# A change to a kernel

A Trainium2 kernel in Tile for eight cores. Each change is traced through the code before it is run; then its result is given, and at the end why.

## The inputs

From the reference program:

~~~python
kernel_name = 'mk_prb_d1_jaxref_r4_92fa31'
~~~

The reference program's inputs, by name, type and shape, before any split over the cores:

~~~text
L0_attn_x: bfloat16 [2, 1024, 512]
L0_attn_Wq: bfloat16 [512, 512]
L0_attn_Wk: bfloat16 [512, 512]
L0_attn_Wv: bfloat16 [512, 512]
L0_attn_Wo: bfloat16 [512, 512]
L0_ffn_router_weight: bfloat16 [8, 512]
L0_ffn_e_score_correction_bias: bfloat16 [8]
L0_ffn_gate_w: bfloat16 [8, 352, 512]
L0_ffn_up_w: bfloat16 [8, 352, 512]
L0_ffn_down_w: bfloat16 [8, 512, 352]
L0_ffn_shared_gate_w: bfloat16 [704, 512]
L0_ffn_shared_up_w: bfloat16 [704, 512]
L0_ffn_shared_down_w: bfloat16 [512, 704]
~~~

## The kernel

This version passes the check below.

~~~python
import concourse.bass as bass
from concourse import masks, mybir
BF = mybir.dt.bfloat16
F32 = mybir.dt.float32
ALU = mybir.AluOpType
ACTF = mybir.ActivationFunctionType
AX = mybir.AxisListType
GROUPS = [list(range(8))]
T = 1024
NT = 8
D = 512
KB = 4
E = 8
IE = 88
IS = 176
FH = E * IE + IS
NF = 7
HD = 32
def input_shard_spec():
    q = ("core_b", "hbm")
    return {
        "L0_attn_x": ("core_a", None, None),
        "L0_attn_Wq": (q, None),
        "L0_attn_Wk": (q, None),
        "L0_attn_Wv": (q, None),
        "L0_attn_Wo": (None, q),
        "L0_ffn_gate_w": (None, q, None),
        "L0_ffn_up_w": (None, q, None),
        "L0_ffn_down_w": (None, None, q),
        "L0_ffn_shared_gate_w": (q, None),
        "L0_ffn_shared_up_w": (q, None),
        "L0_ffn_shared_down_w": (None, q),
    }
def frows(t):
    return min(128, FH - 128 * t)
def kernel(tc, ins, outs):
    nc = tc.nc
    out = outs[0]
    x = ins["L0_attn_x"][0]
    cwD = nc.dram_tensor("cw_bounce", [E, T], BF)
    from contextlib import ExitStack
    with ExitStack() as st:
        cst = st.enter_context(tc.sbuf_pool(name="cst", bufs=1))
        big = st.enter_context(tc.sbuf_pool(name="big", bufs=1))
        wk = st.enter_context(tc.sbuf_pool(name="wk", bufs=3))
        pp = st.enter_context(tc.sbuf_pool(name="pp", bufs=4))
        ps = st.enter_context(tc.psum_pool(name="ps", bufs=1))
        def mm(shape, dt=F32, name="mm"):
            return ps.tile(shape, dt, name=name, tag="mm", bufs=4)
        def sp(shape, name="sp"):
            return ps.tile(shape, F32, name=name, tag="sp", bufs=2)
        xs = big.tile([128, NT, D], BF, name="xs")
        xv = x.rearrange("(t p) f -> p t f", p=128)
        for i in range(4):
            nc.sync.dma_start(out=xs[:, 2 * i:2 * i + 2, :], in_=xv[:, 2 * i:2 * i + 2, :])
        wT = big.tile([128, 3, KB, 128], BF, name="wT")
        for i, n in enumerate(("Wq", "Wk", "Wv")):
            nc.sync.dma_start_transpose(out=wT[:, i], in_=ins["L0_attn_" + n][:, :])
        seed = cst.tile([128, 1], F32, name="seed")
        nc.vector.memset(seed[:], 0.0)
        nc.scalar.activation(seed[:], seed[:], ACTF.Exp)
        rw = cst.tile([E, D], BF, name="rw")
        nc.scalar.dma_start(out=rw[:], in_=ins["L0_ffn_router_weight"][:, :])
        bias_b = cst.tile([128, E], BF, name="bias_b")
        nc.scalar.dma_start(out=bias_b[:], in_=ins["L0_ffn_e_score_correction_bias"][:].partition_broadcast(128))
        guT = big.tile([128, 2, KB, FH], BF, name="guT")
        for c0 in (0, E * IE // 2):
            for i, name in enumerate(("gate_w", "up_w")):
                flat = ins["L0_ffn_" + name][:, :, :].rearrange("e i d -> (e i) d")
                c1 = c0 + E * IE // 2
                nc.sync.dma_start_transpose(out=guT[:, i, :, c0:c1], in_=flat[c0:c1, :])
        for i, name in enumerate(("gate_w", "up_w")):
            nc.sync.dma_start_transpose(out=guT[:, i, :, E * IE:FH], in_=ins["L0_ffn_shared_" + name][:, :])
        woT = big.tile([128, D], BF, name="woT")
        nc.sync.dma_start_transpose(out=woT[:].unsqueeze(1), in_=ins["L0_attn_Wo"][:, :])
        dn = big.tile([128, KB, 128 * NF], BF, name="dn")
        dT = big.tile([128, NF, D], BF, name="dT")
        dw = ins["L0_ffn_down_w"]
        nc.gpsimd.memset(dn[:, :, FH:128 * NF], 0.0)
        for b in range(KB):
            nc.sync.dma_start(
                out=dn[:, b, 0:E * IE].rearrange("p (e j) -> p e j", e=E),
                in_=dw[:, 128 * b:128 * b + 128, :].rearrange("e p j -> p e j"))
        nc.sync.dma_start(out=dn[:, :, E * IE:FH],
                          in_=ins["L0_ffn_shared_down_w"][:, :].rearrange("(b p) f -> p b f", p=128))
        def down_weights():
            for b in range(KB):
                nc.sync.dma_start_transpose(out=dT[:, :, 128 * b:128 * b + 128], in_=dn[:, b, :])
        ident = cst.tile([128, 128], BF, name="ident")
        masks.make_identity(nc, ident[:])
        mhalf = cst.tile([128, NT], F32, name="mhalf")
        nc.gpsimd.memset(mhalf[:], -0.5)
        ident4 = cst.tile([128, 128], BF, name="ident4")
        nc.gpsimd.tensor_scalar(out=ident4[:], in0=ident[:], scalar1=0.25, scalar2=None, op0=ALU.mult)
        mA = cst.tile([128, 4, 128], BF, name="mA")
        mB = cst.tile([128, 32], BF, name="mB")
        i32 = cst.tile([128, 32], BF, name="i32")
        def build_masks():
            nc.gpsimd.memset(mA[:].rearrange("p a b -> p (a b)").bitcast(F32), 0.0)
            nc.gpsimd.memset(mB[:], -30000.0)
            for g in range(4):
                r = slice(32 * g, 32 * g + 32)
                nc.gpsimd.affine_select(out=mB[r, :], in_=mB[r, :], pattern=[[1, 32]], compare_op=ALU.is_ge,
                                        fill=0.0, base=0, channel_multiplier=-1)
            with nc.allow_low_precision("sums of a one and zeros"):
                nc.vector.tensor_reduce(out=i32[:], in_=ident[:].rearrange("p (g c) -> p c g", g=4), axis=AX.X,
                                        op=ALU.add)
            for b in range(4):
                nc.vector.tensor_copy(mA[:, b, 32 * b:32 * b + 31], i32[:, 1:32])
                if b > 0:
                    nc.vector.tensor_copy(mA[:, b, 0:32 * b], i32[:, 0:1].broadcast_to([128, 32 * b]))
        qT = big.tile([128, T], BF, name="qT")
        kT = big.tile([128, T], BF, name="kT")
        vS = big.tile([128, NT, 128], BF, name="vS")
        PT = [big.tile([128, 4 * t + 4, 128], BF, name=f"PT{t}") for t in range(NT)]
        rdx = [cst.tile([128, 4, HD], BF, name=f"rdx{t}") for t in range(NT)]
        order = tc.manual_schedule(engines={mybir.EngineType.PE, mybir.EngineType.Pool, mybir.EngineType.DVE,
                                           mybir.EngineType.Activation, mybir.EngineType.SP})
        st.enter_context(order)
        rwT = cst.tile([128, KB, E], BF, name="rwT")
        def warm(n):
            pt = mm([128, 128], F32, "warm")
            for i in range(n):
                nc.tensor.matmul(pt[:], lhsT=ident[:], rhs=ident[:], start=True, stop=True)
        def router_weights():
            pt = mm([128, KB, E], BF, "pt")
            for k in range(KB):
                nc.tensor.transpose(pt[:, k, :], rw[:, 128 * k:128 * k + 128], ident[0:E, 0:E])
            nc.scalar.copy(rwT[:], pt[:])
        xnT = big.tile([128, KB, T], BF, name="xnT")
        mv = cst.tile([128, NT, 2], F32, name="mv")
        rstd = cst.tile([128, NT], F32, name="rstd")
        lg = mm([128, NT, E], F32, "lg")
        stt = cst.tile([128, NT, 6], F32, name="stt")
        xn = big.tile([128, NT, D], BF, name="xn")
        nmn = cst.tile([128, NT], F32, name="nmn")
        junk = [cst.tile([128, D], BF, name=f"junk{i}") for i in range(2)]
        RD = D ** -0.5
        def stats(t):
            nc.vector.bn_stats(stt[:, t, :], xs[:, t, :])
            nc.vector.bn_aggr(mv[:, t, :], stt[:, t, :])
        def stats_act(t):
            nc.scalar.activation(junk[0][:], xs[:, t, :], ACTF.Identity, scale=-RD / D, accum_out=nmn[:, t:t + 1])
            nc.scalar.activation(junk[1][:], xs[:, t, :], ACTF.Square, scale=RD, bias=nmn[:, t:t + 1],
                                 accum_out=mv[:, t, 1:2])
        def mean_act(t):
            nc.gpsimd.tensor_scalar(out=mv[:, t, 0:1], in0=nmn[:, t:t + 1], scalar1=-1.0 / RD, scalar2=None,
                                    op0=ALU.mult)
        def ln_rstd(a, b):
            ts = slice(a, b)
            nc.gpsimd.tensor_scalar(out=rstd[:, ts], in0=mv[:, ts, 1], scalar1=1e-5, scalar2=None, op0=ALU.add)
            nc.gpsimd.tensor_tensor(rstd[:, ts], rstd[:, ts], mhalf[:, ts], ALU.pow)
        def norm(t):
            nc.vector.tensor_scalar(out=xn[:, t, :], in0=xs[:, t, :], scalar1=mv[:, t, 0:1], scalar2=rstd[:, t:t + 1],
                                    op0=ALU.subtract, op1=ALU.mult)
        def xn_trans(t, evac=nc.scalar.copy):
            pt = mm([128, KB, 128], BF, "pt")
            for k in range(KB):
                nc.tensor.transpose(pt[:, k, :], xn[:, t, 128 * k:128 * k + 128], ident[:])
            evac(xnT[:, :, 128 * t:128 * t + 128], pt[:])
        part_qk, part_v = {}, {}
        def proj_qk(j):
            n, c = j // 2, 256 * (j % 2)
            if j % 2 == 0:
                part_qk[n] = [sp([128, 2, 512], "qk")[:, 0, :] if n == 0 else mm([128, 512], F32, "qk")
                              for _ in range(2)]
            for i in range(2):
                for k in range(KB):
                    nc.tensor.matmul(part_qk[n][i][:, c:c + 256], lhsT=wT[:, i, k, :],
                                     rhs=xnT[:, k, 256 * j:256 * j + 256], start=(k == 0), stop=(k == KB - 1))
        def evac_q(n):
            nc.scalar.mul(qT[:, 512 * n:512 * n + 512], part_qk[n][0], HD ** -0.5)
        def evac_k(n):
            nc.vector.tensor_copy(kT[:, 512 * n:512 * n + 512], part_qk[n][1])
        def proj_v(j, evac=nc.scalar.copy):
            n = j // 2
            if j % 2 == 0:
                part_v[n] = mm([128, 4, 128], F32, "vp")
            vp = part_v[n]
            for t in (2 * j, 2 * j + 1):
                for k in range(KB):
                    nc.tensor.matmul(vp[:, t % 4, :], lhsT=xnT[:, k, 128 * t:128 * t + 128],
                                     rhs=wT[:, 2, k, :], start=(k == 0), stop=(k == KB - 1))
            if j % 2:
                evac(vS[:, 4 * n:4 * n + 4, :], vp[:])
        def router(t):
            for k in range(KB):
                nc.tensor.matmul(lg[:, t, :], lhsT=xnT[:, k, 128 * t:128 * t + 128], rhs=rwT[:, k, :],
                                 start=(k == 0), stop=(k == KB - 1))
        gtie = cst.tile([128, NT, 4], F32, name="gtie")
        etie = cst.tile([128, NT, E], F32, name="etie")
        ezer = cst.tile([128, NT, E], F32, name="ezer")
        CWB = big.tile([128, NF - 1, T], BF, name="CWB")
        def tie_breaks():
            nc.gpsimd.iota(etie[:], pattern=[[0, NT], [1, E]], base=0, channel_multiplier=0,
                           allow_small_or_imprecise_dtypes=True)
            nc.gpsimd.tensor_scalar(out=gtie[:], in0=etie[:, :, 0:4], scalar1=-2.0 ** -22, scalar2=None, op0=ALU.mult)
            nc.gpsimd.tensor_scalar(out=ezer[:], in0=etie[:], scalar1=-1e-30, scalar2=None, op0=ALU.mult)
            nc.gpsimd.tensor_scalar(out=etie[:], in0=etie[:], scalar1=-2.0 ** -22, scalar2=1.0, op0=ALU.mult, op1=ALU.add)
            nc.gpsimd.memset(CWB[64:128, 5, :].bitcast(F32), 1.001937866210938)
        def choose(n):
            for _ in range(n):
                next(routing[0], None)
        soft, dens, turned = {}, [], {}
        def turn(qt, hs):
            Ph = turned.pop((qt, hs))
            for i, h in enumerate(hs):
                pt = mm([128, NT, 128], BF, "turn")
                for j in range(qt + 1):
                    nc.tensor.transpose(pt[:, j, :], Ph[:, i, 128 * j:128 * j + 128], ident[:])
                (nc.scalar.copy if i == 0 else nc.vector.tensor_copy)(
                    PT[qt][:, (qt + 1) * h:(qt + 1) * (h + 1), :], pt[:, 0:qt + 1, :])
        def invert():
            while dens:
                o, den = dens.pop(0)
                rd = wk.tile([128, 4], F32, name="rd")
                nc.vector.reciprocal(rd[:], den[:])
                nc.vector.tensor_copy(o[:], rd[:].unsqueeze(2).broadcast_to([128, 4, HD]))
        def scores(qt, hs):
            w = 128 * (qt + 1)
            qs = slice(128 * qt, 128 * qt + 128)
            if hs[0] == 0:
                soft[qt] = wk.tile([128, 4], F32, name="nm", bufs=4), wk.tile([128, 4], F32, name="den", bufs=4)
            nm, den = soft[qt]
            P = pp.tile([128, 2048], BF, name="P", bufs=5)
            Ph = P[:, 0:len(hs) * w].rearrange("p (h k) -> p h k", k=w)
            s = [sp([128, 2, 512], "sc") for _ in range(2)]
            row = {h: slice(32 * h, 32 * h + 32) for h in hs}
            n = len(hs) // 2
            if n == 2:
                sh = {h: s[h // 2][:, h % 2, 0:w] for h in hs}
            else:
                sh = {h: s[i][:].rearrange("p a b -> p (a b)")[:, 0:w] for i, h in enumerate(hs)}
            for c in range(0, w, 512):
                c2 = min(c + 512, w)
                for h in hs:
                    nc.tensor.matmul(sh[h][:, c:c2], lhsT=qT[row[h], qs], rhs=kT[row[h], c:c2],
                                     start=True, stop=c2 < w, tile_position=(32 * h, 0))
            for b in range(4):
                for h in hs:
                    c = w - 128 + 32 * b
                    nc.tensor.matmul(sh[h][:, c:c + 32], lhsT=mA[row[h], b, :], rhs=mB[row[h], :],
                                     start=False, stop=b == 3, tile_position=(32 * h, 0))
            for a in range(2):
                h = hs[n * a]
                nc.vector.tensor_reduce(out=nm[:, h:h + n], in_=s[a][:, :, 0:w] if n == 2 else sh[h], axis=AX.X,
                                        op=ALU.max, negate=True)
            choose(2)
            flush()
            def exps(a):
                for i in range(n * a, n * a + n):
                    h = hs[i]
                    nc.scalar.activation(Ph[:, i, :], sh[h], ACTF.Exp, bias=nm[:, h:h + 1],
                                         accum_out=den[:, h:h + 1])
            def close():
                if (qt, hs[0]) < (NT - 2, 2):
                    nc.sync.dma_start_transpose(out=PT[qt][:, hs[0] * (qt + 1):(hs[-1] + 1) * (qt + 1), :],
                                                in_=P[:, 0:len(hs) * w])
                else:
                    turned[qt, hs] = Ph
                if hs[-1] == 3:
                    dens.append((rdx[qt], den))
            return [lambda: exps(0), lambda: exps(1), close]
        R3 = [128, NT, E]
        cw = cst.tile([128, E, NT], BF, name="cw")
        def route():
            score = cst.tile(R3, F32, name="score")
            nc.scalar.activation(score[:], lg[:], ACTF.Tanh, scale=0.5)
            nc.vector.tensor_scalar(out=score[:], in0=score[:], scalar1=0.5, scalar2=0.5, op0=ALU.mult, op1=ALU.add)
            yield
            sfc = cst.tile(R3, F32, name="sfc")
            nc.vector.tensor_tensor(sfc[:], score[:], bias_b[:].unsqueeze(1).broadcast_to(R3), ALU.add)
            yield
            sft = cst.tile(R3, F32, name="sft")
            nc.vector.tensor_tensor(sft[:], sfc[:], etie[:], ALU.mult)
            yield
            def top2(v, n, nm):
                sh = [128, NT, n]
                m1 = wk.tile([128, NT], F32, name=nm + "m1")
                nc.vector.tensor_reduce(out=m1[:], in_=v[:], axis=AX.X, op=ALU.max)
                yield
                o1 = wk.tile(sh, F32, name=nm + "o1")
                nc.vector.tensor_tensor(o1[:], v[:], m1[:].unsqueeze(2).broadcast_to(sh), ALU.is_equal)
                yield
                nc.vector.scalar_tensor_tensor(out=o1[:], in0=o1[:], scalar=-3e38, in1=v[:], op0=ALU.mult, op1=ALU.add)
                yield
                m2 = wk.tile([128, NT], F32, name=nm + "m2")
                nc.vector.tensor_reduce(out=m2[:], in_=o1[:], axis=AX.X, op=ALU.max)
                yield
                sl = wk.tile(sh, F32, name=nm + "s")
                nc.vector.tensor_tensor(sl[:], v[:], m2[:].unsqueeze(2).broadcast_to(sh), ALU.is_ge)
                yield
                return sl
            gsum = cst.tile([128, NT, 4], F32, name="gsum")
            sv = sfc[:].rearrange("p t (g s) -> p t g s", s=2)
            nc.vector.tensor_tensor(gsum[:], sv[:, :, :, 0], sv[:, :, :, 1], ALU.add)
            yield
            gab = cst.tile([128, NT, 4], F32, name="gab")
            nc.vector.scalar_tensor_tensor(out=gab[:], in0=gsum[:], scalar=-1.0, in1=gsum[:], op0=ALU.mult, op1=ALU.max)
            yield
            nc.vector.tensor_tensor(gab[:], gab[:], gtie[:], ALU.mult)
            yield
            nc.vector.tensor_tensor(gsum[:], gsum[:], gab[:], ALU.add)
            yield
            gsel = yield from top2(gsum, 4, "g")
            msk = cst.tile(R3, F32, name="msk")
            nc.vector.tensor_tensor(msk[:].rearrange("p t (g s) -> p t g s", s=2),
                                    sft[:].rearrange("p t (g s) -> p t g s", s=2),
                                    gsel[:].unsqueeze(3).broadcast_to([128, NT, 4, 2]), ALU.mult)
            yield
            nc.vector.tensor_tensor(msk[:], msk[:], ezer[:], ALU.add)
            yield
            esel = yield from top2(msk, E, "e")
            wsel = cst.tile(R3, F32, name="wsel")
            nc.vector.tensor_tensor(wsel[:], score[:], esel[:], ALU.mult)
            yield
            wsum = cst.tile([128, NT], F32, name="wsum")
            nc.vector.tensor_reduce(out=wsum[:], in_=wsel[:], axis=AX.X, op=ALU.add)
            yield
            nc.vector.tensor_scalar(out=wsum[:], in0=wsum[:], scalar1=1e-20, scalar2=None, op0=ALU.add)
            yield
            wrec = cst.tile([128, NT], F32, name="wrec")
            nc.vector.reciprocal(wrec[:], wsum[:])
            yield
            nc.vector.scalar_tensor_tensor(out=cw[:].rearrange("p e t -> p t e"), in0=wsel[:], scalar=2.5,
                                           in1=wrec[:].unsqueeze(2).broadcast_to(R3), op0=ALU.mult, op1=ALU.mult)
            yield
        def spread_weights():
            pt = mm([64, 128], BF, "ptc")
            nc.tensor.transpose(pt[:], cw[:].rearrange("p e t -> p (e t)"), ident[:])
            cwT = cst.tile([64, 128], BF, name="cwT")
            nc.scalar.copy(cwT[:], pt[:])
            nc.sync.dma_start(out=cwD.rearrange("e (t p) -> (e t) p", p=128), in_=cwT[:])
            for t in range(NF - 1):
                f = 128 * t
                while f < min(128 * t + 128, E * IE):
                    e = f // IE
                    f2 = min((e + 1) * IE, 128 * t + 128)
                    nc.sync.dma_start(out=CWB[f - 128 * t:f2 - 128 * t, t, :],
                                      in_=cwD[e:e + 1, :].broadcast_to([f2 - f, T]))
                    f = f2
        oTs = {}
        def pv(blk):
            po = mm([128, 256], F32, "po")
            for half in range(2):
                qt = 2 * blk + half
                for j in range(qt + 1):
                    for h in range(4):
                        nc.tensor.matmul(po[32 * h:32 * h + 32, 128 * half:128 * half + 128],
                                         lhsT=vS[:, j, 32 * h:32 * h + 32], rhs=PT[qt][:, (qt + 1) * h + j, :],
                                         start=j == 0, stop=j == qt, tile_position=(0, 32 * h))
            pr = mm([128, 256], BF, "pr")
            for half in range(2):
                nc.tensor.transpose(pr[:, 128 * half:128 * half + 128],
                                    rdx[2 * blk + half][:].rearrange("p h d -> p (h d)"), ident[:])
            rdT = wk.tile([128, 256], BF, name="rdT", bufs=2)
            nc.scalar.copy(rdT[:], pr[:])
            oT = oTs[blk] = wk.tile([128, 256], BF, name="oT", bufs=4)
            nc.vector.tensor_tensor(oT[:], po[:], rdT[:], ALU.mult)
        hT = big.tile([128, NF, T], BF, name="hT")
        up = [(t, n) for n in range(2) for t in range(NF)]
        halves, deferred = {}, []
        def flush():
            while deferred:
                deferred.pop(0)()
                choose(2)
        def product(i, which):
            t, n = up[i]
            r = frows(t)
            o = mm([128, 512], F32, "gu")
            for k in range(KB):
                nc.tensor.matmul(o[0:r, :], lhsT=guT[:, which, k, 128 * t:128 * t + r],
                                 rhs=xnT[:, k, 512 * n:512 * n + 512], start=(k == 0), stop=(k == KB - 1))
            return r, o
        def gate(i):
            r, g = product(i, 0)
            th = wk.tile([128, 512], F32, name="th", bufs=3)
            nc.scalar.activation(th[0:r, :], g[0:r, :], ACTF.Tanh, scale=0.5)
            a = halves[i] = wk.tile([128, 512], BF, name="sil", bufs=6)
            deferred.append(lambda: nc.vector.scalar_tensor_tensor(
                out=a[0:r, :], in0=th[0:r, :], scalar=1.0, in1=g[0:r, :], op0=ALU.add, op1=ALU.mult))
        def hidden(i, pool):
            t, n = up[i]
            cs = slice(512 * n, 512 * n + 512)
            r, u = product(i, 1)
            a = halves.pop(i)
            if pool:
                b = wk.tile([128, 512], BF, name="ub", bufs=6)
                nc.scalar.mul(b[0:r, :], u[0:r, :], 0.5)
                nc.gpsimd.tensor_tensor(hT[0:r, t, cs], a[0:r, :], b[0:r, :], ALU.mult)
            else:
                nc.vector.scalar_tensor_tensor(out=hT[0:r, t, cs], in0=a[0:r, :], scalar=0.5, in1=u[0:r, :],
                                               op0=ALU.mult, op1=ALU.mult)
        def weigh(n):
            for tw, cs in unweighted[:n]:
                nc.gpsimd.tensor_tensor(hT[:, tw, cs], hT[:, tw, cs], CWB[:, tw, cs], ALU.mult)
                unweighted.remove((tw, cs))
        ET = mybir.EngineType
        build_masks()
        warm(44)
        for t in (1, 3):
            stats_act(t)
        stats(0)
        ln_rstd(0, 1)
        stats(2)
        mean_act(1)
        ln_rstd(1, 3)
        stats(4)
        norm(0)
        norm(1)
        norm(2)
        mean_act(3)
        ln_rstd(3, 5)
        stats(5)
        ln_rstd(5, 6)
        norm(3)
        stats(7)
        norm(4)
        stats(6)
        ln_rstd(6, 8)
        norm(5)
        xn_trans(0)
        warm(4)
        xn_trans(1)
        warm(4)
        xn_trans(2)
        proj_qk(0)
        xn_trans(3)
        router_weights()
        proj_v(0)
        xn_trans(4)
        norm(6)
        norm(7)
        proj_qk(1)
        xn_trans(5)
        evac_q(0)
        evac_k(0)
        proj_v(1)
        tie_breaks()
        for t in range(4):
            router(t)
        steps = [(qt, (0, 1, 2, 3)) for qt in range(4)]
        steps += [(qt, hs) for qt in range(4, NT) for hs in ((0, 1), (2, 3))]
        steps = iter(steps)
        unweighted, pending = [], []
        def later(n):
            for _ in range(n):
                if pending:
                    pending.pop(0)()
        def softmax():
            later(3)
            pending.extend(scores(*next(steps)))
            invert()
        def up_gate(i):
            flush()
            gate(i)
            later(2)
        def up_hidden(i):
            flush()
            hidden(i, i < 12)
            later(2)
            if up[i][0] < NF - 1:
                unweighted.append((up[i][0], slice(512 * up[i][1], 512 * up[i][1] + 512)))
        routing = [iter(())]
        softmax()
        xn_trans(6, nc.vector.tensor_copy)
        xn_trans(7)
        up_gate(0)
        for t in range(4, NT):
            router(t)
        routing[0] = route()
        choose(2)
        up_hidden(0)
        choose(1)
        softmax()
        up_gate(1)
        choose(1)
        proj_v(2)
        proj_v(3)
        up_hidden(1)
        choose(1)
        proj_qk(2)
        softmax()
        proj_qk(3)
        evac_q(1)
        evac_k(1)
        for k in range(4, 2 * len(up)):
            i = k // 2
            if k % 2 == 0:
                up_gate(i)
            else:
                up_hidden(i)
                if i > 4:
                    weigh(2 if i > 6 else 1)
            if k in (6, 10, 13, 16, 19, 23, 27):
                softmax()
            else:
                choose(3)
            if k == 9:
                choose(99)
                spread_weights()
            if k == 14:
                down_weights()
            if k in (12, 21):
                pv(0 if k == 12 else 1)
        later(3)
        weigh(len(unweighted))
        ychs = {}
        YS = 288
        sums = {}
        def down(tt, first=0, last=NF):
            if first > 0:
                parts = sums[tt]
            elif tt < NT - 1:
                y = mm([128, D], F32, "y")
                parts = [(y[:], slice(0, D))]
            else:
                y = [sp([128, 2, 512], "y") for _ in range(2)]
                parts = [(y[0][:, 0, 0:YS], slice(0, YS)), (y[1][:, 0, 0:D - YS], slice(YS, D))]
            sums[tt] = parts
            for t in range(first, last):
                r = frows(t)
                for o, cs in parts:
                    nc.tensor.matmul(o, lhsT=hT[0:r, t, 128 * tt:128 * tt + 128], rhs=dT[0:r, t, cs],
                                     start=(t == 0), stop=False)
            if tt == NT - 1 and last == NF:
                for o, cs in parts:
                    nc.tensor.matmul(o, lhsT=ident4[:], rhs=xs[:, tt, cs], start=False, stop=False)
        def project(tt):
            parts = sums.pop(tt)
            ych = ychs[tt] = wk.tile([128, D], BF, name="ych", bufs=6)
            half = tt % 2
            for i, (y, cs) in enumerate(parts):
                nc.tensor.matmul(y, lhsT=oTs[tt // 2][:, 128 * half:128 * half + 128], rhs=woT[:, cs],
                                 start=False, stop=True)
                if len(parts) == 1:
                    nc.vector.scalar_tensor_tensor(out=ych[:], in0=xs[:, tt, :], scalar=0.25, in1=y,
                                                   op0=ALU.mult, op1=ALU.add)
                elif i == 0:
                    nc.vector.tensor_copy(ych[:, cs], y)
                else:
                    nc.scalar.copy(ych[:, cs], y)
        recvs = [xn[:, tt, :].rearrange("p (r f) -> p r f", r=8) for tt in range(NT)]
        dnf = dn[:].rearrange("p b f -> p (b f)")
        fins = [v.rearrange("p (b r f) -> p b r f", b=2, r=8)
                for v in [dnf[:, 1024 * i:1024 * i + 1024] for i in range(3)] + [CWB[:, i, :] for i in range(5)]]
        def send(i, dst, src, **pattern):
            inc = cc.remote_dma_broadcast_einops(dst, src, remote_sem=cc.sems[i], **pattern)
            cc.wait_inc(cc.sems[i], inc, acquire=[dst])
        def scatter(tt):
            send(2 * tt, recvs[tt], ychs[tt][:], rearrange="R p (S f) -> S p R f")
        def gather(tt):
            red = wk.tile([128, 2, 64], BF, name="red", bufs=2)
            rv = recvs[tt].rearrange("p (b r) f -> p b r f", b=2)
            t2 = wk.tile([128, 2, 2, 64], F32, name="t2", bufs=2)
            eng = nc.gpsimd if tt < 4 else nc.vector
            eng.tensor_tensor(t2[:], rv[:, :, 0:2], rv[:, :, 2:4], ALU.add)
            eng.tensor_tensor(red[:], t2[:, :, 0], t2[:, :, 1], ALU.add)
            send(2 * tt + 1, fins[tt], red[:], repeat="R p b f -> S p b R f")
        def store(tt):
            nc.sync.dma_start(out=out[:, 128 * tt:128 * tt + 128].rearrange("b p f -> p b f"),
                              in_=fins[tt].rearrange("p b r f -> p b (r f)"))
        flush()
        invert()
        down(0)
        project(0)
        st.enter_context(tc.manual_schedule(engines={ET.PE, ET.DVE, ET.Activation}))
        cc = st.enter_context(tc.collective(
            replica_groups=GROUPS, sems=2 * NT, shared_outs=recvs + fins))
        scatter(0)
        def finish(tt):
            gather(tt)
            store(tt)
        def tile(tt, before=None):
            down(tt)
            project(tt)
            if before is not None:
                finish(before)
            scatter(tt)
        pv(2)
        tile(1)
        turn(6, (2, 3))
        softmax()
        later(3)
        tile(2, 0)
        down(3, 0, 5)
        turn(7, (0, 1))
        down(3, 5)
        project(3)
        finish(1)
        scatter(3)
        softmax()
        later(3)
        invert()
        tile(4, 2)
        finish(3)
        tile(5)
        finish(4)
        turn(7, (2, 3))
        down(6)
        finish(5)
        pv(3)
        down(7, 0, 4)
        project(6)
        scatter(6)
        down(7, 4)
        project(7)
        scatter(7)
        finish(6)
        finish(7)
~~~

## The check

Each version is built for the chip and then run in the instruction-level simulator with its race detector on. The run must end, and the outputs must be finite and agree with the reference within bounds. A version can fail by a data race, a semaphore race, a deadlock, NaN or inf, wrong values, a read of memory that it has not written, or a refusal by the build. The simulator fills memory that was never written with NaN and refuses most reads of bytes that still belong to an earlier tile. Tile gives a tile its slot at its first write; tiles of one tag take their slots in the order in which the code first writes them, while other ready work may be reordered; a deadlock over slots is found when the kernel is built.

## Change 1, to the kernel above

~~~diff
--- before.py
+++ after.py
@@ -90,6 +90,8 @@
         masks.make_identity(nc, ident[:])
         mhalf = cst.tile([128, NT], F32, name="mhalf")
         nc.gpsimd.memset(mhalf[:], -0.5)
+        mone = cst.tile([128, NT], F32, name="mone")
+        nc.gpsimd.memset(mone[:], -1.0)
         ident4 = cst.tile([128, 128], BF, name="ident4")
         nc.gpsimd.tensor_scalar(out=ident4[:], in0=ident[:], scalar1=0.25, scalar2=None, op0=ALU.mult)
         mA = cst.tile([128, 4, 128], BF, name="mA")
@@ -266,64 +268,67 @@
         def route():
             score = cst.tile(R3, F32, name="score")
             nc.scalar.activation(score[:], lg[:], ACTF.Tanh, scale=0.5)
-            nc.vector.tensor_scalar(out=score[:], in0=score[:], scalar1=0.5, scalar2=0.5, op0=ALU.mult, op1=ALU.add)
+            nc.gpsimd.tensor_scalar(out=score[:], in0=score[:], scalar1=0.5, scalar2=0.5, op0=ALU.mult, op1=ALU.add)
             yield
             sfc = cst.tile(R3, F32, name="sfc")
-            nc.vector.tensor_tensor(sfc[:], score[:], bias_b[:].unsqueeze(1).broadcast_to(R3), ALU.add)
+            nc.gpsimd.tensor_tensor(sfc[:], score[:], bias_b[:].unsqueeze(1).broadcast_to(R3), ALU.add)
             yield
             sft = cst.tile(R3, F32, name="sft")
-            nc.vector.tensor_tensor(sft[:], sfc[:], etie[:], ALU.mult)
+            nc.gpsimd.tensor_tensor(sft[:], sfc[:], etie[:], ALU.mult)
             yield
             def top2(v, n, nm):
                 sh = [128, NT, n]
                 m1 = wk.tile([128, NT], F32, name=nm + "m1")
-                nc.vector.tensor_reduce(out=m1[:], in_=v[:], axis=AX.X, op=ALU.max)
+                nc.gpsimd.tensor_reduce(out=m1[:], in_=v[:], axis=AX.X, op=ALU.max)
                 yield
                 o1 = wk.tile(sh, F32, name=nm + "o1")
-                nc.vector.tensor_tensor(o1[:], v[:], m1[:].unsqueeze(2).broadcast_to(sh), ALU.is_equal)
+                nc.gpsimd.tensor_tensor(o1[:], v[:], m1[:].unsqueeze(2).broadcast_to(sh), ALU.is_equal)
                 yield
-                nc.vector.scalar_tensor_tensor(out=o1[:], in0=o1[:], scalar=-3e38, in1=v[:], op0=ALU.mult, op1=ALU.add)
+                nc.gpsimd.tensor_scalar(out=o1[:], in0=o1[:], scalar1=-3e38, scalar2=None, op0=ALU.mult)
+                nc.gpsimd.tensor_tensor(o1[:], o1[:], v[:], ALU.add)
                 yield
                 m2 = wk.tile([128, NT], F32, name=nm + "m2")
-                nc.vector.tensor_reduce(out=m2[:], in_=o1[:], axis=AX.X, op=ALU.max)
+                nc.gpsimd.tensor_reduce(out=m2[:], in_=o1[:], axis=AX.X, op=ALU.max)
                 yield
                 sl = wk.tile(sh, F32, name=nm + "s")
-                nc.vector.tensor_tensor(sl[:], v[:], m2[:].unsqueeze(2).broadcast_to(sh), ALU.is_ge)
+                nc.gpsimd.tensor_tensor(sl[:], v[:], m2[:].unsqueeze(2).broadcast_to(sh), ALU.is_ge)
                 yield
                 return sl
             gsum = cst.tile([128, NT, 4], F32, name="gsum")
             sv = sfc[:].rearrange("p t (g s) -> p t g s", s=2)
-            nc.vector.tensor_tensor(gsum[:], sv[:, :, :, 0], sv[:, :, :, 1], ALU.add)
+            nc.gpsimd.tensor_tensor(gsum[:], sv[:, :, :, 0], sv[:, :, :, 1], ALU.add)
             yield
             gab = cst.tile([128, NT, 4], F32, name="gab")
-            nc.vector.scalar_tensor_tensor(out=gab[:], in0=gsum[:], scalar=-1.0, in1=gsum[:], op0=ALU.mult, op1=ALU.max)
-            yield
-            nc.vector.tensor_tensor(gab[:], gab[:], gtie[:], ALU.mult)
-            yield
-            nc.vector.tensor_tensor(gsum[:], gsum[:], gab[:], ALU.add)
+            nc.gpsimd.tensor_scalar(out=gab[:], in0=gsum[:], scalar1=-1.0, scalar2=None, op0=ALU.mult)
+            nc.gpsimd.tensor_tensor(gab[:], gab[:], gsum[:], ALU.max)
+            yield
+            nc.gpsimd.tensor_tensor(gab[:], gab[:], gtie[:], ALU.mult)
+            yield
+            nc.gpsimd.tensor_tensor(gsum[:], gsum[:], gab[:], ALU.add)
             yield
             gsel = yield from top2(gsum, 4, "g")
             msk = cst.tile(R3, F32, name="msk")
-            nc.vector.tensor_tensor(msk[:].rearrange("p t (g s) -> p t g s", s=2),
+            nc.gpsimd.tensor_tensor(msk[:].rearrange("p t (g s) -> p t g s", s=2),
                                     sft[:].rearrange("p t (g s) -> p t g s", s=2),
                                     gsel[:].unsqueeze(3).broadcast_to([128, NT, 4, 2]), ALU.mult)
             yield
-            nc.vector.tensor_tensor(msk[:], msk[:], ezer[:], ALU.add)
+            nc.gpsimd.tensor_tensor(msk[:], msk[:], ezer[:], ALU.add)
             yield
             esel = yield from top2(msk, E, "e")
             wsel = cst.tile(R3, F32, name="wsel")
-            nc.vector.tensor_tensor(wsel[:], score[:], esel[:], ALU.mult)
+            nc.gpsimd.tensor_tensor(wsel[:], score[:], esel[:], ALU.mult)
             yield
             wsum = cst.tile([128, NT], F32, name="wsum")
-            nc.vector.tensor_reduce(out=wsum[:], in_=wsel[:], axis=AX.X, op=ALU.add)
-            yield
-            nc.vector.tensor_scalar(out=wsum[:], in0=wsum[:], scalar1=1e-20, scalar2=None, op0=ALU.add)
+            nc.gpsimd.tensor_reduce(out=wsum[:], in_=wsel[:], axis=AX.X, op=ALU.add)
+            yield
+            nc.gpsimd.tensor_scalar(out=wsum[:], in0=wsum[:], scalar1=1e-20, scalar2=None, op0=ALU.add)
             yield
             wrec = cst.tile([128, NT], F32, name="wrec")
-            nc.vector.reciprocal(wrec[:], wsum[:])
-            yield
-            nc.vector.scalar_tensor_tensor(out=cw[:].rearrange("p e t -> p t e"), in0=wsel[:], scalar=2.5,
-                                           in1=wrec[:].unsqueeze(2).broadcast_to(R3), op0=ALU.mult, op1=ALU.mult)
+            nc.gpsimd.tensor_tensor(wrec[:], wsum[:], mone[:], ALU.pow)
+            yield
+            nc.gpsimd.tensor_scalar(out=wrec[:], in0=wrec[:], scalar1=2.5, scalar2=None, op0=ALU.mult)
+            nc.gpsimd.tensor_tensor(cw[:].rearrange("p e t -> p t e"), wsel[:],
+                                    wrec[:].unsqueeze(2).broadcast_to(R3), ALU.mult)
             yield
         def spread_weights():
             pt = mm([64, 128], BF, "ptc")
@@ -469,7 +474,7 @@
         for t in range(4, NT):
             router(t)
         routing[0] = route()
-        choose(2)
+        choose(99)
         up_hidden(0)
         choose(1)
         softmax()
~~~

### Trace

1. Hunks in order.
   - Setup adds `mone`, a [128, 8] F32 tile in `cst`, with a Pool memset to -1.0.
   - `route()`: every `nc.vector` call becomes `nc.gpsimd`. This covers five `tensor_reduce` executions: two in each of the two `top2` calls, and one for `wsum`.
   - Three `scalar_tensor_tensor` sites are each split into a `tensor_scalar` and a `tensor_tensor`, on `o1`, `gab` and `wrec`/`cw`. The reciprocal becomes `pow` with `mone`.
   - `choose(2)` after the second router loop becomes `choose(99)`. No PSUM tag, DMA or explicit semaphore is added.

2. Can Pool reach every operand? The only PSUM operand in `route()` is `lg`, read by `nc.scalar.activation(score[:], lg[:], ACTF.Tanh, scale=0.5)`, which stays on ScalarE. The rest are `cst` or `wk` tiles in SBUF, among them `score`, `bias_b`, `etie`, `gtie`, `ezer`, `gsum`, `msk`, `wsel`, `cw`. The Trainium skill's PSUM page forbids GpSimd any PSUM access, and no new operand breaks that.

3. Are the operations legal on Pool? `mult`, `add` and `pow` already appear there, for example `nc.gpsimd.tensor_tensor(rstd[:, ts], rstd[:, ts], mhalf[:, ts], ALU.pow)`. New on Pool are `max`, `is_equal` and `is_ge` in `tensor_tensor`, and `tensor_reduce` along `AX.X`.
   - The Trainium skill's GPSIMD page recommends VectorE for free-axis reductions, and for elementwise work because of speed. It does not say whether a free-axis reduction is refused on Pool.
   - The forms are plain FP32: `[128, 8, 4]` or `[128, 8, 8]` reduced to `[128, 8]`. No printed line shows a refusal, and none shows Pool accepting this reduction either. This remains the open risk.

4. Shapes. `sv[:, :, :, 0]` is [128, 8, 4] with element step 2, matching `gsum`. In `msk`, all three operands are [128, 8, 4, 2], with `gsel` broadcast by step 0. `wrec` broadcasts [128, 8] to [128, 8, 8]. The output `cw[:].rearrange("p e t -> p t e")` has the same shape with swapped free steps. Each access takes its partitions from dim 0, so every Q7 core stays on its own 16 partitions.

5. Does the split arithmetic agree?
   - `o1` is 1 or 0 after `is_equal`. Multiplied by -3e38 it is -3e38 or -0; adding `v` gives -3e38 at the maximum and `v` elsewhere. Both are finite in FP32 (limit about 3.4e38), as in the fused form.
   - `gab` is -gsum, then max(-gsum, gsum), which is |gsum|. The in-place read and write have identical element positions.
   - `cw` was (wsel·2.5)·wrec and is now wsel·(wrec·2.5). That can differ by FP32 rounding before the BF16 store.

6. Can `pow` yield NaN or inf? Scores are 0.5·tanh+0.5, so not negative beyond rounding. `esel` picks two of eight, and `wsum` has 1e-20 added. A positive base to -1 is finite even at 1e-20, namely 1e20. `mone` is filled over all [128, 8] before use. This is the reciprocal, with small rounding at most.

7. Do top-two decisions change? The bias add, tie multiplies and group sums are the same FP32 operations; the skill's GPSIMD page says the ordinary elementwise path computes in fp32. Maximum reductions select an input value, so `is_equal` still finds it. `msk` still adds `ezer`, from 0 down to -7e-30, so ties among masked zeros stay broken.

8. Does `choose(99)` read anything not yet written? Before it, `tie_breaks()` writes `etie`, `gtie` and `ezer` on Pool. `router(0..3)` runs after `tie_breaks`, and `router(4..7)` runs just before `routing[0] = route()`. Those last routers read `xnT` columns from `xn_trans(6)` and `xn_trans(7)`, also emitted earlier. All eight slices of `lg` thus precede Tanh. `bias_b` has its DMA in setup.

9. Does the generator finish in 99 steps? Four group steps, three opening steps, two `top2` runs of five yields each, two mask steps and five closing steps make 24 yields. `choose` uses `next(routing[0], None)`, so the excess is harmless, as are the later `choose(1)`, `choose(2)` and `choose(3)` calls. At k == 9, `choose(99)` is empty, and `spread_weights()` reads a completed `cw`.

10. Could emitting all Pool work here deadlock? Pool now has the route chain before `up_hidden(0)`'s product. That chain waits on ACT's Tanh, which waits on the PE routers, all emitted earlier. Nothing in it needs `up_hidden(0)` or a later softmax. Conversely `up_hidden(0)` uses a fresh `ub` (6 slots) and `hT`, waiting only on earlier Pool work. No cycle forms.

11. Slots. `gm1`, `go1`, `gm2`, `gs` and their `e` counterparts are distinct names, each allocated once with `bufs=3`. `lg` occupies one of four `mm` slots, and its last read is the Tanh at the same program point as before, since `choose(2)` already emitted that first step. PSUM release order therefore does not move. `mone` adds 32 data bytes per partition plus any padding, a small growth.

12. Pool-to-Pool ordering: does the two-instruction form race, as in `o1[:], o1[:], v[:]`? The skill's GPSIMD page warns of stale reads across cores where consecutive Pool instructions read another core's partitions. Here every read is of the same partition. Tile also tracks the RAW and WAW dependencies by access history and emits any needed wait. Cross-engine edges include ACT to Pool through `score`, and Pool to PE through `cw` at `nc.tensor.transpose(pt[:], cw[:]...`. Both are ordinary tile accesses and get semaphores.

13. Low precision: the `wsum` add reduction outputs F32, and the only BF16 output is `cw`, an elementwise multiply as before. No guarded BF16 accumulation is introduced.

14. Weighing. Ordering, slots, numerics and initialisation close. The riskiest new access is `nc.gpsimd.tensor_reduce(out=m1[:], in_=v[:], axis=AX.X, op=ALU.max)`, whose operands are all SBUF FP32 written by earlier Pool work; its acceptance on Pool is not shown by any line. If it fails, a build refusal comes first. On the printed lines the forecast is a pass, with that refusal as the substantial alternative.

Verdict before the run: it passes the check (chance of passing: 56 in 100).

### Result

The version was refused by the build.

~~~text
AssertionError: tensor_tensor on nc.gpsimd: max with in0 dt.float32, in1 dt.float32 and out dt.float32 has no Pool-engine datapath: with a floating-point out the Pool engine runs only pow, or add, subtract and mult on floating-point inputs (neuron-cc: NCC_IBIR766 "the Pool engine only supports pow/add/subtract/mult for float TensorTensor", or NCC_IXCG966 / NCC_IXCG083 when in0 is a 32- or 64-bit integer); use nc.vector.tensor_tensor
~~~

## Trying a fix

The message refuses `max` in a Pool `tensor_tensor` with in0, in1 and out all float32: with a floating-point output Pool runs only pow, add, subtract and mult. The line is `nc.gpsimd.tensor_tensor(gab[:], gab[:], gsum[:], ALU.max)`, reached before `top2` first runs. Change 1 set it off by splitting the fused VectorE form and putting its `max` on Pool. The same slip stands twice in `top2`, with `is_equal` into `o1` and `is_ge` into `sl`. The repair tried here gives these three operations to VectorE and leaves the surrounding mult and add work on Pool. The two max reductions, not yet reached, likely lack a Pool form too, so they join the comparisons that consume them. The `wsum` reduction carries a similar doubt, but its sum can stay on Pool as pairwise adds, which the message permits.

~~~diff
--- before.py
+++ after.py
@@ -280,8 +280,8 @@
                 sh = [128, NT, n]
                 m1 = wk.tile([128, NT], F32, name=nm + "m1")
-                nc.gpsimd.tensor_reduce(out=m1[:], in_=v[:], axis=AX.X, op=ALU.max)
+                nc.vector.tensor_reduce(out=m1[:], in_=v[:], axis=AX.X, op=ALU.max)
                 yield
                 o1 = wk.tile(sh, F32, name=nm + "o1")
-                nc.gpsimd.tensor_tensor(o1[:], v[:], m1[:].unsqueeze(2).broadcast_to(sh), ALU.is_equal)
+                nc.vector.tensor_tensor(o1[:], v[:], m1[:].unsqueeze(2).broadcast_to(sh), ALU.is_equal)
                 yield
                 nc.gpsimd.tensor_scalar(out=o1[:], in0=o1[:], scalar1=-3e38, scalar2=None, op0=ALU.mult)
@@ -289,8 +289,8 @@
                 yield
                 m2 = wk.tile([128, NT], F32, name=nm + "m2")
-                nc.gpsimd.tensor_reduce(out=m2[:], in_=o1[:], axis=AX.X, op=ALU.max)
+                nc.vector.tensor_reduce(out=m2[:], in_=o1[:], axis=AX.X, op=ALU.max)
                 yield
                 sl = wk.tile(sh, F32, name=nm + "s")
-                nc.gpsimd.tensor_tensor(sl[:], v[:], m2[:].unsqueeze(2).broadcast_to(sh), ALU.is_ge)
+                nc.vector.tensor_tensor(sl[:], v[:], m2[:].unsqueeze(2).broadcast_to(sh), ALU.is_ge)
                 yield
                 return sl
@@ -301,5 +301,5 @@
             gab = cst.tile([128, NT, 4], F32, name="gab")
             nc.gpsimd.tensor_scalar(out=gab[:], in0=gsum[:], scalar1=-1.0, scalar2=None, op0=ALU.mult)
-            nc.gpsimd.tensor_tensor(gab[:], gab[:], gsum[:], ALU.max)
+            nc.vector.tensor_tensor(gab[:], gab[:], gsum[:], ALU.max)
             yield
             nc.gpsimd.tensor_tensor(gab[:], gab[:], gtie[:], ALU.mult)
@@ -320,5 +320,8 @@
             yield
             wsum = cst.tile([128, NT], F32, name="wsum")
-            nc.gpsimd.tensor_reduce(out=wsum[:], in_=wsel[:], axis=AX.X, op=ALU.add)
+            wpair = cst.tile([128, NT, 4], F32, name="wpair")
+            nc.gpsimd.tensor_tensor(wpair[:], wsel[:, :, 0:4], wsel[:, :, 4:8], ALU.add)
+            nc.gpsimd.tensor_tensor(wpair[:, :, 0:2], wpair[:, :, 0:2], wpair[:, :, 2:4], ALU.add)
+            nc.gpsimd.tensor_tensor(wsum[:], wpair[:, :, 0], wpair[:, :, 1], ALU.add)
             yield
             nc.gpsimd.tensor_scalar(out=wsum[:], in0=wsum[:], scalar1=1e-20, scalar2=None, op0=ALU.add)
~~~

Every Pool `tensor_tensor` left in `route()` is add, mult or pow, and no reduction stays there. `wpair` adds 128 data bytes per partition; only two terms per token are selected, so the addition order leaves the sum unchanged. The chain now alternates between Pool and VectorE, but its inputs all come from earlier code and Tile adds the waits, so no cycle forms. SBUF space and an unseen rule on another Pool form remain the risks, both small. Chance of passing: 87 in 100.

The patched version passed the check.

The patched version passed; it was not run on a chip. The patch cures the fault for the check: no `max`, `is_equal` or `is_ge` remains in a Pool `tensor_tensor`. It gives up part of the move, since five printed lines return to VectorE. The try guessed that Pool lacks the max reductions. No run tested that or the `wpair` adds alone, so neither is shown to be needed. The code shows no other place to mend.

## Why change 1 failed

The deciding rule comes from the build's message: on Pool, a `tensor_tensor` with floating-point inputs and a floating-point output is accepted or refused by its ALU operation. SBUF operands and matching shapes do not settle it. Before the change, `nc.vector` protected these lines: the absolute value of `gsum` and both `top2` comparisons ran there. The message's rule covers the comparisons too, whose outputs are F32, though the build stopped before it reached them. Whether Pool would accept the free-axis `tensor_reduce` calls was not run.

On a chip. The build refuses this version, so no program exists and nothing reaches a chip.

The trace in hindsight. Step 3 went wrong. It listed "New on Pool are `max`, `is_equal` and `is_ge` in `tensor_tensor`", but then weighed only `tensor_reduce` and wrote "No printed line shows a refusal". Nothing was checked about the three ALU operations themselves.

Sorting the Pool `tensor_tensor` calls by operation would have flagged the risk: the passing kernel uses only `pow`, `mult` and `add` there, while its `max` operations and its `tensor_tensor` comparisons stand on `nc.vector`.

The Trainium skill's GPSIMD page steers elementwise max to VectorE; the reason it gives there is speed.

Step 14 repeated the miss by ranking `tensor_reduce` as the riskiest access, though its "build refusal" alternative was the right kind of failure. Step 10 is wrong that `up_hidden(0)` waits only on earlier Pool work: its Pool product also waits for ScalarE's `ub` and VectorE's `sil`. Neither needs the route chain, so its finding of no cycle stands. The 24 yields in step 9 and the five reductions in step 1 hold on a recount. The patched version keeps those 24 yields, because its three pairwise adds share one step.

To carry over. When elementwise work moves from the Vector engine to Pool, check each instruction's ALU operation against its input and output dtypes, not just its operands' memory. By the message, a `tensor_tensor` there with a floating-point output runs only `pow`, or `add`, `subtract` and `mult` on floating-point inputs, so `max` and comparisons with a floating-point output fall outside it.
